# A change to a kernel

A Trainium2 kernel in raw Bass. Each change is traced through the code before it is run; then its result is given, and at the end why.

## The inputs

From the reference program:

~~~python
kernel_name = 'mk_decoder_preln_d1_seqx_r4_4fdc66'
~~~

The reference program's inputs, by name, type and shape:

~~~text
x: float32 [16, 256, 256]
ctx_1024: float32 [16, 77, 256]
L0_attn_W: float32 [256, 768]
L0_xattn_Wq: float32 [256, 256]
L0_xattn_bq: float32 [256]
L0_xattn_Wk: float32 [256, 256]
L0_xattn_bk: float32 [256]
L0_xattn_Wv: float32 [256, 256]
L0_xattn_bv: float32 [256]
L0_ffn_Wfc_s: float32 [256, 1024]
L0_ffn_bfc_s: float32 [1024]
L0_ffn_Wproj_s: float32 [1024, 256]
L0_ffn_bproj_s: float32 [256]
L0_ffn_Wr: float32 [256, 8]
L0_ffn_Wfc: float32 [8, 256, 1024]
L0_ffn_bfc: float32 [8, 1024]
L0_ffn_Wproj: float32 [8, 1024, 256]
L0_ffn_bproj: float32 [8, 256]
~~~

## The kernel

This version passes the check below. Parts that the changes do not touch are left out, as marked.

~~~python
from contextlib import ExitStack
import concourse.bass as bass
from concourse import mybir
F32 = mybir.dt.float32
F16 = mybir.dt.float16
I32 = mybir.dt.int32
U32 = mybir.dt.uint32
ALU = mybir.AluOpType
ACT = mybir.ActivationFunctionType
AX = mybir.AxisListType
ds = bass.ds
P = 128
LN_EPS = 1e-5
ATTN_EPS = 1e-6
W_SCALE = 256.0
A_SCALE = 16.0
UNSCALE = 1.0 / (W_SCALE * A_SCALE)
LAG = 4
SLOTS = 4
def decoder_layer(nc, x, ctx_in, attn_w, wq_in, bq_in, wk_in, bk_in, wv_in, bv_in,
                  fc_s, bfc_s, proj_s, bproj_s, wr_in, fc, bfc, proj, bproj, out):
    B, S, D = x.shape
    CK = ctx_in.shape[1]
    E, _, H = fc.shape
    T = B * S
    TB = S // P
    TILES = T // P
    DK = D // P
    FC = H // P
    BLK = S
    NSH = T // BLK
    NRT = 2 * T // BLK + E - 1
    NBLK = NSH + NRT
    ROW = D + E + 1
    HALVES = 2 * (E + 1)
    SCALE = float(D) ** -0.5 / (A_SCALE * A_SCALE)
    assert 2 * E == NSH
    PADS = 3
    PAD_STEPS = NRT // PADS
    assert NRT % 4 == 3 and NRT % PADS == 0 and PAD_STEPS == B - 3
    assert S == 256 and D == 256 and H == 1024 and CK <= P
    rows_dram = nc.dram_tensor("rows_by_expert", [NRT * BLK, ROW], F32).ap()
    rows16_dram = rows_dram.bitcast(F16).rearrange("(n r) w -> n r w", r=BLK)[:, :, 0:2 * D]
    x2_dram = nc.dram_tensor("x2_residual", [T, D], F32).ap()
    def tiles_of(ap, b):
        return ap.rearrange("(b t p) n -> b p t n", t=TB, p=P)[ds(b, 1)].rearrange("b p t n -> p (b t) n")
    out_rows = out.rearrange("b s d -> (b s) d")
    x_rows = x.rearrange("b s d -> (b s) d")
    with ExitStack() as stack:
        def sb(name, shape, dt):
            return stack.enter_context(nc.sbuf_tensor(name, shape, dt))
        def pb(name, shape, dt=F32):
            return stack.enter_context(nc.psum_tensor(name, shape, dt))
        def sem(name):
            return stack.enter_context(nc.semaphore(name))
        w1 = sb("w1_parts", [P, HALVES * 2048], F16)
        w2 = sb("w2_parts", [P, HALVES * 2048], F16)
        rows = sb("rows", [P, TILES, ROW], F32)
        rows16 = rows[:, :, :].bitcast(F16)
        rows_i = rows[:, :, :].bitcast(I32)
        stage1 = sb("stage_w1", [P, 1024], F32)
        stage2 = sb("stage_w2", [P, 4, 256], F32)
        ident = sb("ident", [P, P], F32)
        earlier = sb("earlier", [P, P], F16)
        ones16 = sb("ones16", [P, P], F16)
        NB1 = (E + 1) * FC
        bias_cols = sb("bias_columns", [P, NB1 + 2 * DK], F32)
        bq = bias_cols[:, NB1:NB1 + DK]
        bk = bias_cols[:, NB1 + DK:NB1 + 2 * DK]
        stats = sb("stats", [P, 3, TB, 6], F32)
        mv = sb("mean_var", [P, 3, TB, 2], F32)
        var_eps = sb("var_eps", [P, 3 * TB], F32)
        minus_half = sb("minus_half", [P, 3 * TB], F32)
        carrier = sb("wait_carrier", [P, 1], F32)
        rstd = sb("rstd", [P, 3 * TB], F32)
        nmax = sb("nmax", [P, TB], F32)
        nbias = sb("nbias", [P, TB], F32)
        psum_p = sb("p_sum", [P, TB], F32)
        rinv = sb("rinv", [P, TB], F32)
        zden = sb("z_den", [P, TB], F32)
        zinv = sb("z_inv", [P, TB], F32)
        lg = sb("logits", [P, TB, E], F32)
        max8 = sb("max8", [P, TB, 8], F32)
        max8_at = sb("max8_at", [P, TB, 8], U32)
        top = sb("top_values", [P, TILES, 2], F32)
        top_f = sb("top_experts", [P, TILES, 2], F32)
        dest = sb("dest_rows", [P, 2, TILES], I32)
        blk_expert = sb("block_expert", [P, NRT], I32)
        MW = ROW - D
        FW = MW * TB + 512 + 1024 + 512 + 1024 + 1024 + 256
        fbuf = sb("expert_buffers", [P, FW], F32)
        at = [0]
        def cut(n):
            at[0] += n
            return fbuf[:, at[0] - n:at[0]]
# ... lines 96 to 104 left out
        def words(w, first, halves):
            return w[:, first * 2048:(first + halves) * 2048].bitcast(F32)
# ... lines 107 to 109 left out
        def lend(n, pattern=None, **dims):
            for r in regions:
                if r[2] - r[1] >= n:
                    r[1] += n
                    ap = r[0][:, r[1] - n:r[1]]
                    return ap.rearrange(pattern, **dims) if pattern else ap
            raise ValueError("no room")
# ... lines 117 to 141 left out
        wr16 = lend(DK * E).bitcast(F16).rearrange("p (k l n) -> p k l n", k=DK, l=2)
        pad_row = lend(ROW)
        bias_rows = lend(P)
        wq = xn[1]
# ... lines 146 to 152 left out
        def scratch(n):
            route[0][1] += n
            return scratch_words[:, route[0][1] - n:route[0][1]]
        TE = TILES * E
        def te(ap):
            return ap.rearrange("p (t e) -> p t e", e=E)
# ... lines 159 to 162 left out
        iota_i = scratch(TE).bitcast(I32)
        dlog = scratch(TILES)
        edlog = scratch(TILES)
        gden = scratch(TILES)
        g1 = scratch(TILES)
        g2 = scratch(TILES)
        totals = scratch(TE).rearrange("p (e t) -> p e t", e=E)
        keep = scratch(TE).rearrange("p (e t) -> p e t", e=E)
# ... lines 171 to 173 left out
        chosen = te(scratch(TE))
        dest_f = scratch(2 * TILES).rearrange("p (j t) -> p j t", j=2)
        nblk_i = scratch(E).bitcast(I32)
        nblk_i2 = scratch(E).bitcast(I32)
# ... lines 178 to 208 left out
        for name in ("proj_loaded0 proj_loaded1 proj_hi proj_lo const_loaded x_loaded ctx_loaded w1_loaded w2_loaded "
# ... lines 210 to 218 left out
                     "route_step route_iota exp_gate counts_done picked_ready routed rows_sent "
                     "up_done gelu_done g_hi g_ready down_done y_read y_ready "
                     "meta_taken carried meta_loaded xT_loaded0 xT_loaded1 x2blk_loaded b2_loaded "
                     "y_stored0 y_stored1 y_added").split():
            s[name] = sem(name)
        block = stack.enter_context(nc.Block())
        def live(b):
            return not isinstance(b, int) or 0 <= b < B
        def got(eng, name, b):
            eng.wait_ge(s[name], b + 1)
        def got_if(eng, name, b):
            if isinstance(b, int):
                b = min(b, B - 1)
                if b < 0:
                    return
            eng.wait_ge(s[name], b + 1)
        def apart(eng):
            eng.wait_ge(s["ones_set"], 1)
        def steps(eng, step, first, end):
            for i in range(-2, first):
                step(i)
            with eng.Fori(first, end) as i:
                step(i)
            for i in range(end, B + LAG + 1):
                step(i)
        def half_of(i):
            return 2 * E + i if isinstance(i, int) and i in (0, 1) else None
        def stream(eng, body):
            body(0, 0, False, None)
            for G in range(1, NSH):
                body(G, G % 2, False, "shared")
            body(NSH, 0, True, "shared", slot=0, nth=1)
            for n in range(1, NRT):
                body(NSH + n, n % 2, True, "routed", slot=n % SLOTS, nth=n // 2 + 1)
        def is_last(G):
            return isinstance(G, int) and G == NBLK - 1
        def next_kind(G, routed):
            if is_last(G):
                return None
            return "routed" if routed or (isinstance(G, int) and G == NSH - 1) else "shared"
# ... lines 259 to 261 left out
        def _(sp):
            def load(dst, src):
                sp.dma_start(dst, src).then_inc(s["const_loaded"], 16)
            sp.dma_start(rows[:, 0:TB, 0:D], tiles_of(x_rows, 0)).then_inc(s["x_loaded"], 16)
            for k in range(DK):
                rows_k = slice(k * P, (k + 1) * P)
                sp.dma_start(flat_stage[k][:, 0:3 * D], attn_w[rows_k, :]).then_inc(s[f"proj_loaded{k}"], 16)
            load(wq, wq_in.rearrange("(k p) n -> p k n", p=P))
            load(wk, wk_in.rearrange("(k p) n -> p k n", p=P))
            load(wv, wv_in.rearrange("(k p) n -> p k n", p=P))
            load(wr, wr_in.rearrange("(k p) n -> p k n", p=P))
            load(bias_rows[0:E * FC, :], bfc.rearrange("e (c p) -> (e c) p", p=P))
            load(bias_rows[E * FC:NB1, :], bfc_s.rearrange("(c p) -> c p", p=P))
            load(bias_rows[NB1:NB1 + DK, :], bq_in.rearrange("(k p) -> k p", p=P))
            load(bias_rows[NB1 + DK:NB1 + 2 * DK, :], bk_in.rearrange("(k p) -> k p", p=P))
            load(bv, bv_in.rearrange("(a n) -> a n", a=1).broadcast_to([P, D]))
            w1_shared = fc_s.rearrange("(k p) f -> k p f", p=P)
            w2_shared = proj_s.rearrange("(h c p) n -> h p c n", p=P, c=4)
            def load_half(half, before):
                shared = isinstance(half, int) and half >= 2 * E
                a = w1_shared[half - 2 * E] if shared else w1_half[ds(half, 1)].rearrange("a p f -> p (a f)")
                c = w2_shared[half - 2 * E] if shared else w2_half[ds(half, 1)].rearrange("a p c n -> p (a c) n")
                sp.wait_ge(s["w1_lo"], before)
                sp.dma_start(stage1[:, :], a).then_inc(s["w1_loaded"], 16)
                sp.wait_ge(s["w2_lo"], before)
                sp.dma_start(stage2[:, :, :], c).then_inc(s["w2_loaded"], 16)
            def turn_norm(n, b):
                got(sp, f"lo{n + 1}_ready", b)
                got_if(sp, "q_done" if n == 0 else "scores_done", b - 1)
                sp.dma_start_transpose(xnT[n].rearrange("p t l k n -> p (t l k) n"),
                                       halves16[n].rearrange("p t l n -> p (t l n)")).then_inc(s[f"turned{n + 1}"], 16)
            def step(i):
                if isinstance(i, int) and i == 0:
                    sp.wait_ge(s["proj_lo"], 1)
                if (half := half_of(i)) is not None:
                    load_half(half, half - 2 * E)
                if live(i - 2):
                    turn_norm(1, i - 2)
                if live(i - 4):
                    b = i - 4
                    got(sp, "lo3_ready", b)
                    got_if(sp, "logits_done", b - 1)
                    for t in range(TB):
                        sp.dma_start_transpose(store[:, ds(b, 1), t].rearrange("p b l k n -> p (b l k) n"),
                                               rows16[:, ds(b * TB + t, 1), 0:2 * D].rearrange("p a n -> p (a n)"))\
                            .then_inc(s["turned3"], 16)
                if live(i + 1):
                    turn_norm(0, i + 1)
                b = i + 3
                if (isinstance(b, int) and 1 <= b < B) or not isinstance(b, int):
                    sp.wait_ge(s["x_loaded"], b * 16)
                    sp.dma_start(rows[:, ds(b * TB, TB), 0:D], tiles_of(x_rows, b)).then_inc(s["x_loaded"], 16)
                if not isinstance(i, int) or 1 <= i <= PAD_STEPS:
                    n = i - 1
                    sp.dma_start(rows_dram.rearrange("(n q p) w -> n p q w", p=P, q=PADS * TB)[ds(n, 1)]
                                 .rearrange("n p q w -> p (n q) w"),
                                 pad_row.rearrange("p (q w) -> p q w", q=1).broadcast_to([P, PADS * TB, ROW]))\
                        .then_inc(s["pads_stored"], 16)
                if live(i - 1):
                    b = i - 1
                    sp.wait_ge(s["ctxT_done"], b)
                    sp.dma_start(ctx_sb[0:CK, :], ctx_in[ds(b, 1)].rearrange("b s d -> s (b d)"))\
                        .then_inc(s["ctx_loaded"], 16)
                if live(i - 3):
                    b = i - 3
                    got(sp, "x2_ready", b)
                    sp.wait_ge(s["x2_stored"], b * 16)
                    sp.dma_start(tiles_of(x2_dram, b), rows[:, ds(b * TB, TB), 0:D])\
                        .then_inc(s["x2_stored"], 16)
            sp.wait_ge(s["pow_set"], 4)
            for i in range(-2, B + LAG + 1):
                step(i)
            sp.wait_ge(s["logits_done"], B)
            sp.wait_ge(s["pads_stored"], PAD_STEPS * 16)
            def load_b2(G, e):
                sp.wait_ge(s["y_read"], G)
                src = bproj_s.rearrange("(a n) -> a n", a=1) if isinstance(e, int) else bproj[ds(e, 1)]
                sp.dma_start(b2blk, src.broadcast_to([P, D])).then_inc(s["b2_loaded"], 16)
            def finish_shared(G, parity):
                got(sp, "y_ready", G)
                sp.dma_start(tiles_of(out_rows, G), ybuf[parity]).then_inc(s[f"y_stored{parity}"], 16)
            def shared_block(G, parity):
                if isinstance(G, int) and G == 0:
                    sp.wait_ge(s["x2_stored"], B * 16)
                else:
                    sp.wait_ge(s["y_ready"], G)
                sp.dma_start(x2blk, tiles_of(x2_dram, G)).then_inc(s["x2blk_loaded"], 16)
                load_b2(G, E)
                if not (isinstance(G, int) and G == 0):
                    finish_shared(G - 1, 1 - parity)
            for G in range(NSH - 1):
                load_half(G, G + 2)
                shared_block(G, G % 2)
            load_half(NSH - 1, NSH + 1)
            sp.wait_ge(s["rows_sent"], 2 * TILES * 16)
            def load_rows(n):
                sp.wait_ge(s["meta_taken"], n)
                sp.dma_start(meta, tiles_of(rows_dram, n)[:, :, D:ROW]).then_inc(s["meta_loaded"], 16)
            def load_xT(n, parity):
                if not (isinstance(n, int) and n < 2):
                    sp.wait_ge(s["up_done"], FC * (n + (NSH - 1)))
                sp.dma_start_transpose(xT[parity].rearrange("p l k n -> p (l k) n"),
                                       rows16_dram[ds(n, 1)].rearrange("a r w -> (a r) w")).then_inc(s[f"xT_loaded{parity}"], 16)
            def expert_of(n):
                return sp.value_load(blk_expert[0:1, ds(n, 1)], min_val=0, max_val=E - 1)
            load_rows(0)
            shared_block(NSH - 1, (NSH - 1) % 2)
# ... lines 369 to 375 left out
                for c in range(2):
                    load_xT(2 * j + (2 + c), c)
                    load_b2(2 * j + (1 + c + NSH), expert_of(2 * j + (1 + c)))
                    if c == 0:
                        load_rows(2 * j + 3)
                    else:
                        load_rows(2 * j + 4)
            load_xT(NRT - 1, (NRT - 1) % 2)
            load_b2(NRT - 2 + NSH, expert_of(NRT - 2))
            load_b2(NRT - 1 + NSH, expert_of(NRT - 1))
        @block.gpsimd
        def _(pool):
            pool.memset(minus_half[:, :], -0.5)
            pool.memset(pad_row, 0.0).then_inc(s["pow_set"], 1)
            pool.memset(ident[:, :], 0.0).then_inc(s["pow_set"], 1)
            pool.memset(earlier[:, :], 1.0).then_inc(s["pow_set"], 1)
            pool.wait_ge(s["pow_set"], 2)
            pool.affine_select(out=ident[:, :], in_=ident[:, :], compare_op=ALU.not_equal, fill=1.0,
                               base=0, pattern=[[-1, P]], channel_multiplier=1).then_inc(s["ident_set"], 1)
            pool.memset(pad_row.bitcast(I32)[:, ROW - 1:ROW], T).then_inc(s["pow_set"], 1)
            pool.wait_ge(s["pow_set"], 3)
            pool.affine_select(out=earlier[:, :], in_=earlier[:, :], compare_op=ALU.is_gt, fill=0.0,
                               base=0, pattern=[[1, P]], channel_multiplier=-1).then_inc(s["ident_set"], 1)
            def convert_lo(half, before):
                pool.wait_ge(s["w1_hi"], before + 1)
                pool.tensor_tensor(w1[:, ds(half * 2048 + 1024, 1024)], stage1[:, :], w1[:, ds(half * 2048, 1024)],
                                   ALU.subtract).then_inc(s["w1_lo"], 1)
            def step(i):
                if (half := half_of(i)) is not None:
                    convert_lo(half, half - 2 * E)
                if not isinstance(i, int) or i < B + LAG - 1:
                    pool.wait_ge(s["var_ready"], i + 3)
                    pool.tensor_tensor(rstd[:, :], var_eps[:, :], minus_half[:, :], ALU.pow)\
                        .then_inc(s["rstd_ready"], 1)
            steps(pool, step, LAG, B)
            pool.wait_ge(s["logits_done"], B)
            pool.wait_ge(s["lo3_ready"], B)
            pool.iota(iota_i, [[0, TILES], [1, E]], base=0, channel_multiplier=0).then_inc(s["route_iota"], 1)
            pool.iota(iota_blk_i, [[1, NRT]], base=0, channel_multiplier=0).then_inc(s["route_iota"], 1)
            pool.memset(keep, 1.0).then_inc(s["route_iota"], 1)
            pool.memset(ones_e, 1.0)
            pool.wait_ge(s["route_iota"], 3)
            pool.memset(keep[:, :, 0:1], 0.0).then_inc(s["route_iota"], 1)
            pool.iota(rows_i[:, :, ROW - 1], [[P, TILES]], base=0, channel_multiplier=1)\
                .then_inc(s["route_iota"], 1)
            pool.wait_ge(s["route_iota"], 5)
            pool.wait_ge(s["routed"], 1)
            pool.wait_ge(s["pads_stored"], PAD_STEPS * 16)
            for t in range(TILES):
                for j in range(2):
                    pool.indirect_dma_start(
                        out=rows_dram, out_offset=bass.IndirectOffsetOnAxis(ap=dest[:, j, t:t + 1].bitcast(U32), axis=0),
                        in_=rows[:, t, :], in_offset=None).then_inc(s["rows_sent"], 16)
            last_token = pool.to_reg(T - 1)
            def add_block(n, slot):
                pool.wait_ge(s["y_ready"], n + (NSH + 1))
                pool.wait_ge(s["carried"], n)
                if isinstance(n, int) and n == 0:
                    for parity in range(2):
                        pool.wait_ge(s[f"y_stored{parity}"], NSH // 2 * 16)
                else:
                    pool.wait_ge(s["y_added"], n * (16 * TB))
                pool.tensor_tensor(carrier[:, :], minus_half[:, 0:1], minus_half[:, 0:1], ALU.add)\
                    .then_inc(s["carried"], 1)
                for t in range(TB):
                    pool.indirect_dma_start(
                        out=out_rows, out_offset=bass.IndirectOffsetOnAxis(ap=token[slot][:, t:t + 1].bitcast(U32), axis=0),
                        in_=ybuf[slot % 2][:, t, :], in_offset=None, bounds_check=last_token, oob_is_err=False,
                        compute_op=ALU.add).then_inc(s["y_added"], 16)
            add_block(0, 0)
            with pool.Fori(0, (NRT - 3) // SLOTS) as j:
                for c in range(SLOTS):
                    add_block(SLOTS * j + (1 + c), (1 + c) % SLOTS)
            for n in range(NRT - 2, NRT):
                add_block(n, n % SLOTS)
            pool.wait_ge(s["y_added"], NRT * TB * 16)
        @block.scalar
        def _(act):
            def copy(dst, src, name):
                act.activation(dst, src, ACT.Copy).then_inc(s[name], 1)
            def convert_w1(half, before):
                act.wait_ge(s["w1_loaded"], (before + 1) * 16)
                act.activation(w1[:, ds(half * 2048, 1024)], stage1[:, :], ACT.Copy, scale=W_SCALE)
                act.activation(stage1[:, :], stage1[:, :], ACT.Copy, scale=W_SCALE).then_inc(s["w1_hi"], 1)
            def convert_w2(half, before):
                act.wait_ge(s["w2_loaded"], (before + 1) * 16)
                act.activation(w2[:, ds(half * 2048, 1024)], flat_stage[1], ACT.Copy, scale=W_SCALE)\
                    .then_inc(s["w2_hi"], 1)
            def high(n, b):
                got(act, f"xn{n + 1}_ready", b)
                if not (isinstance(b, int) and b == 0):
                    act.wait_ge(s[f"turned{n + 1}"], 16 * b)
                act.activation(halves16[n][:, :, 0, :], xn[n], ACT.Copy, scale=A_SCALE).then_inc(s[f"hi{n + 1}_ready"], 1)
            def step(i):
                if live(i - 1):
                    got(act, "state_done", i - 1)
                    copy(state, bank_st[:, :, 0:D + 1], "state_copied")
                if live(i - 2):
                    high(1, i - 2)
                half = half_of(i)
                if half is not None:
# ... lines 477 to 491 left out
                if half is not None:
                    convert_w2(half, half - 2 * E)
                if live(i):
                    got(act, "kv_done", i)
                    got_if(act, "kfeat_ready", i - 1)
                    act.activation(expk, bank_kv[:, :, 0:D], ACT.Exp, scale=UNSCALE).then_inc(s["expk_ready"], 1)
                    got_if(act, "state_done", i - 1)
                    act.activation(kfeat, bank_kv[:, :, 0:D], ACT.Relu, scale=UNSCALE).then_inc(s["reluk_ready"], 1)
                    act.activation(vones[:, :, 0:D], bank_kv[:, :, D:2 * D], ACT.Copy, scale=UNSCALE)\
                        .then_inc(s["v_copied"], 1)
                if live(i - 3):
                    got(act, "pT_done", i - 3)
                    got_if(act, "pv_done", i - 4)
                    copy(probT[0:CK, :], pT_ps[0:CK, :], "pT_copied")
                if live(i + 1) and not (isinstance(i, int) and i == -1):
                    high(0, i + 1)
                if live(i):
                    got(act, "q_done", i)
                    got_if(act, "qfeat_ready", i - 1)
                    act.activation(expq, qps, ACT.Exp, scale=UNSCALE).then_inc(s["expq_ready"], 1)
                    got_if(act, "attn_done", i - 1)
                    act.activation(qfeatT, qps, ACT.Relu, scale=UNSCALE).then_inc(s["reluq_ready"], 1)
                if live(i - 2):
                    got(act, "ctxT_done", i - 2)
                    copy(ctxT, ctxT_ps, "ctxT_copied")
                if isinstance(i, int) and i == 0:
                    act.wait_ge(s["biasT_done"], 1)
                    copy(bias_cols[:, :], biasT_ps, "bias_ready")
                    act.wait_ge(s["wkT_done"], 1)
                    copy(wkT, wT_ps[0], "wkT_copied")
                    act.wait_ge(s["wqT_done"], 1)
                    copy(wqT, wT_ps[1], "wqT_copied")
                    act.activation(wr16[:, :, 0, :], wr, ACT.Copy, scale=W_SCALE).then_inc(s["wr_hi"], 1)
                if isinstance(i, int) and i == 1:
                    act.wait_ge(s["fold_done"], 1)
                    act.activation(fold, fold_ps, ACT.Copy, scale=A_SCALE)
                    act.wait_ge(s["cols_done"], 1)
                    act.activation(fold_cols, cols_ps, ACT.Copy, scale=A_SCALE).then_inc(s["fold_ready"], 1)
                    act.wait_ge(s["fold_ready"], 1)
                if live(i - 2):
                    got(act, "k2v2_done", i - 2)
                    for m in range(DK):
                        act.activation(key16[:, m, 0, :], k2T_ps[:, m, :], ACT.Identity, bias=key_bias[:, m:m + 1])
                    act.activation(row16[0:1, 0, :], row_ps[0:1, :], ACT.Identity, bias=row_bias[0:1, :])\
                        .then_inc(s["key_hi"], 1)
            high(0, 0)
            for k in range(DK):
                act.wait_ge(s[f"proj_loaded{k}"], 16)
                act.activation(proj16[:, k, 0, :], flat_stage[k][:, 0:3 * D], ACT.Copy, scale=W_SCALE)\
                    .then_inc(s["proj_hi"], 1)
            steps(act, step, LAG + 1, B - 1)
            act.wait_ge(s["route_step"], 1)
            act.activation(edlog, dlog, ACT.Exp).then_inc(s["exp_gate"], 1)
            def convert_last(half, w, stage, loaded, done):
                act.wait_ge(s[loaded], (HALVES - 2 * E + half + 1) * 16)
                act.activation(w[:, half * 2048:half * 2048 + 1024], stage, ACT.Copy, scale=W_SCALE).then_inc(s[done], 1)
            def body(G, parity, routed, before, at_start=False, slot=0, prior=None, nth=None):
                e = E
                if routed:
                    e = act.value_load(blk_expert[0:1, ds(G - NSH, 1)], min_val=0, max_val=E - 1)
                for f in range(FC):
                    got(act, "up_done", FC * G + f)
                    if not (isinstance(G, int) and FC * G + f < 2):
                        act.wait_ge(s["g_ready"], FC * G + (f - 1))
                    bias = bias_cols[:, ds(e * FC + f, 1)]
                    act.activation(g32[f % 2], hid[f % 2][:, 0:BLK], ACT.Gelu_apprx_tanh, bias=bias,
                                   scale=UNSCALE).then_inc(s["gelu_done"], 1)
                    if isinstance(G, int) and G < NSH:
                        if f == 2:
                            convert_last(G, w1, stage1[:, :], "w1_loaded", "w1_hi")
                        elif f == 4:
                            convert_last(G, w2, flat_stage[1], "w2_loaded", "w2_hi")
            act.wait_ge(s["logits_done"], B)
            stream(act, body)
        @block.vector
        def _(dve):
            route_count = [0]
            def chain(op, name, count, own=False):
                op.then_inc(s[name], 1)
                if own:
                    apart(dve)
                dve.wait_ge(s[name], count)
            def layer_norm(n, b):
                got_if(dve, f"hi{n + 1}_ready", b - 1)
                if n == 1 and isinstance(b, int) and b == 0:
                    dve.wait_ge(s["cols_done"], 1)
                for t in range(TB):
                    r = rows[:, ds(b * TB + t, 1), 0:D].rearrange("p a n -> p (a n)")
                    op = dve.tensor_scalar(xn[n][:, t, :], r, mv[:, n, t, 0:1],
                                           rstd[:, n * TB + t:n * TB + t + 1], ALU.subtract, ALU.mult)
                op.then_inc(s[f"xn{n + 1}_ready"], 1)
            def low(n, b):
                got(dve, f"hi{n + 1}_ready", b)
                dve.scalar_tensor_tensor(halves16[n][:, :, 1, :], xn[n], A_SCALE, halves16[n][:, :, 0, :],
                                         ALU.mult, ALU.subtract).then_inc(s[f"lo{n + 1}_ready"], 1)
            def split_w2(half, before):
                dve.wait_ge(s["w2_hi"], before + 1)
                dve.scalar_tensor_tensor(w2[:, ds(half * 2048 + 1024, 1024)], flat_stage[1], W_SCALE,
                                         w2[:, ds(half * 2048, 1024)], ALU.mult, ALU.subtract).then_inc(s["w2_lo"], 1)
            def step(i):
                if live(i - 5):
                    got(dve, "logits_done", i - 5)
# ... lines 594 to 649 left out
                        r = rows[:, ds(b * TB + t, 1), 0:D].rearrange("p a n -> p (a n)")
                        op = dve.scalar_tensor_tensor(r, bank_st[:, t, 0:D], zinv[:, t:t + 1], r, ALU.mult, ALU.add)
                    op.then_inc(s["x1_ready"], 1)
                if live(i):
                    got(dve, "reluq_ready", i)
                    dve.scalar_tensor_tensor(qfeatT, expq, 1.0, qfeatT, ALU.min, ALU.add).then_inc(s["qfeat_ready"], 1)
                if live(i - 3):
                    b = i - 3
                    got(dve, "rinv_ready", b)
                    got(dve, "pv_done", b)
                    for t in range(TB):
                        r = rows[:, ds(b * TB + t, 1), 0:D].rearrange("p a n -> p (a n)")
                        op = dve.scalar_tensor_tensor(r, pv_ps[:, t, :], rinv[:, t:t + 1], r, ALU.mult, ALU.add)
                    op.then_inc(s["x2_ready"], 1)
                norms = [(n, b) for n, b in ((0, i + 2), (1, i - 1), (2, i - 3)) if live(b)]
                if norms:
                    for n, b in norms:
                        apart(dve)
                        if n == 0:
                            dve.wait_ge(s["x_loaded"], (b + 1) * 16)
                        else:
                            got(dve, "x1_ready" if n == 1 else "x2_ready", b)
                        for t in range(TB):
                            r = rows[:, ds(b * TB + t, 1), 0:D].rearrange("p a n -> p (a n)")
                            op = dve.bn_stats(stats[:, n, t, :], r)
                    chain(op, "sums_step", i + 3, own=True)
                    for n, b in norms:
                        for t in range(TB):
                            op = dve.bn_aggr(mv[:, n, t, :], stats[:, n, t, :])
                    chain(op, "stats_step", i + 3)
                    dve.tensor_scalar(var_eps[:, :].rearrange("p (n t) -> p n t", n=3), mv[:, :, :, 1], LN_EPS, None,
                                      ALU.add).then_inc(s["var_ready"], 1)
                if live(i - 2):
                    b = i - 2
                    got(dve, "key_hi", b)
                    for m in range(DK):
                        dve.scalar_tensor_tensor(key16[:, m, 1, :], k2T_ps[:, m, :], key_bias[:, m:m + 1],
                                                 key16[:, m, 0, :], ALU.add, ALU.subtract)
                    dve.scalar_tensor_tensor(row16[0:1, 1, :], row_ps[0:1, :], row_bias[0:1, :], row16[0:1, 0, :],
                                             ALU.add, ALU.subtract).then_inc(s["key_ready"], 1)
                    dve.tensor_tensor(v2[0:CK, :], v2_ps[0:CK, :], bv[0:CK, :], ALU.add).then_inc(s["v2_ready"], 1)
                if isinstance(i, int) and i == 1:
                    dve.wait_ge(s["wr_hi"], 1)
                    dve.scalar_tensor_tensor(wr16[:, :, 1, :], wr, W_SCALE, wr16[:, :, 0, :], ALU.mult, ALU.subtract)\
                        .then_inc(s["wr_ready"], 1)
            dve.memset(mv[:, :, :, :], 1.0)
            dve.memset(vones[:, :, D:D + 1], 1.0)
            dve.memset(sixteen, A_SCALE).then_inc(s["sixteen_set"], 1)
            dve.memset(ones16[:, :], 1.0).then_inc(s["ones_set"], 1)
            dve.wait_ge(s["ones_set"], 1)
            steps(dve, step, LAG + 2, B - 2)
            def then(op):
                route_count[0] += 1
                chain(op, "route_step", route_count[0])
            def over_e(ap):
                return ap.rearrange("p (t a) -> p t a", a=1).broadcast_to([P, TILES, E])
            dve.wait_ge(s["top_ready"], B)
            then(dve.tensor_tensor(dlog, top[:, :, 1], top[:, :, 0], ALU.subtract))
            dve.wait_ge(s["route_iota"], 4)
            dve.tensor_copy(iota_te.rearrange("p t e -> p (t e)"), iota_i)
            then(dve.tensor_copy(iota_blk, iota_blk_i))
            for j in range(2):
                op = dve.tensor_tensor(hot[j], iota_te, top_f[:, :, j:j + 1].broadcast_to([P, TILES, E]), ALU.is_equal)
            then(op)
            dve.tensor_tensor(picked.rearrange("p (t e) -> p t e", e=E), hot[0], hot[1], ALU.add)\
                .then_inc(s["picked_ready"], 1)
            def route(part):
                if part == 0:
                    dve.wait_ge(s["exp_gate"], 1)
                    then(dve.tensor_scalar(gden, edlog, 1.0, None, ALU.add))
                    then(dve.reciprocal(g1, gden))
                elif part == 1:
                    then(dve.tensor_tensor(g2, g1, edlog, ALU.mult))
                    dve.tensor_tensor(gated, hot[0], over_e(g1), ALU.mult)
                elif part == 2:
                    then(dve.tensor_tensor(chosen, hot[1], over_e(g2), ALU.mult))
                    then(dve.tensor_tensor(rows[:, :, D:D + E], gated, chosen, ALU.add))
                elif part == 3:
                    dve.wait_ge(s["counts_done"], 1)
                    then(dve.tensor_copy(totals, count_ps[:, 1, :].rearrange("p (t e) -> p e t", e=E)))
                elif part == 4:
                    then(dve.tensor_tensor_scan(upto.rearrange("p e t -> p (e t)"), keep.rearrange("p e t -> p (e t)"),
                                                totals.rearrange("p e t -> p (e t)"), 0.0, ALU.mult, ALU.add))
                elif part == 5:
                    then(dve.tensor_scalar(nblk_i, upto[:, :, TILES - 1], float(BLK - 1), None, ALU.add))
                    then(dve.tensor_scalar(nblk_i2, nblk_i, BLK.bit_length() - 1, None, ALU.logical_shift_right))
                    then(dve.tensor_copy(nblk, nblk_i2))
                elif part == 6:
                    then(dve.tensor_tensor_scan(blk_end, ones_e, nblk, 0.0, ALU.mult, ALU.add))
                    then(dve.tensor_tensor(first_row, blk_end, nblk, ALU.subtract))
                elif part == 7:
                    dve.tensor_tensor(base, upto, totals, ALU.subtract)
                elif part == 8:
                    then(dve.tensor_tensor(past, iota_blk.rearrange("p (n a) -> p n a", a=1).broadcast_to([P, NRT, E]),
                                           blk_end.rearrange("p (a e) -> p a e", a=1).broadcast_to([P, NRT, E]),
                                           ALU.is_ge))
                elif part == 9:
                    then(dve.tensor_reduce(blk_f, past, AX.X, ALU.add))
                    dve.tensor_scalar(blk_expert[:, :], blk_f, float(E - 1), None, ALU.min)
                elif part == 10:
                    then(dve.scalar_tensor_tensor(
                        base, first_row.rearrange("p (e a) -> p e a", a=1).broadcast_to([P, E, TILES]), float(BLK),
                        base, ALU.mult, ALU.add))
                elif part == 11:
# ... lines 754 to 762 left out
            def evacuate(G, parity, shared, prior=None):
                dve.wait_ge(s["down_done"], FC * (G + 1))
                dve.wait_ge(s["b2_loaded"], 16 * (G + 1))
                if not (isinstance(G, int) and G == 0):
# ... lines 767 to 785 left out
            def split_last(half, w, stage, ready, done, chunk):
                dve.wait_ge(s[ready], HALVES - 2 * E + half + 1)
                cols = slice(chunk * 512, chunk * 512 + 512)
                op = dve.scalar_tensor_tensor(w[:, half * 2048 + 1024:half * 2048 + 2048][:, cols], stage[:, cols], W_SCALE,
                                              w[:, half * 2048:half * 2048 + 1024][:, cols], ALU.mult, ALU.subtract)
                if chunk == 1:
                    op.then_inc(s[done], 1)
            def body(G, parity, routed, before, at_start=False, slot=-1, prior=None, nth=None):
                for f in range(FC):
                    c = FC * G + f
                    got(dve, "gelu_done", c)
                    if not (isinstance(c, int) and c < 4):
                        dve.wait_ge(s["down_done"], c - 3)
# ... lines 799 to 825 left out
        def _(pe):
            def tile(t):
                return slice(t * P, (t + 1) * P)
            PASSES = ((0, 0), (0, 1), (1, 0))
            def transpose_weight(dst, w):
                for k in range(DK):
                    for m in range(DK):
                        op = pe.transpose(dst[:, m, tile(k)], w[:, k, tile(m)], ident[:, :])
                return op
            def fold_weights():
# ... lines 836 to 850 left out
                op.then_inc(s["cols_done"], 1)
            def step(i):
                if live(i - 1):
                    b = i - 1
# ... lines 855 to 911 left out
                        for m in range(DK):
                            op = pe.matmul(bank_st[:, t, 0:D + 1], qfeatT[:, m, tile(t)], state[:, m, :],
                                           start=m == 0, stop=m == DK - 1)
                    op.then_inc(s["attn_done"], 1)
                if live(i - 2):
                    b = i - 2
                    pe.wait_ge(s["ctx_loaded"], (b + 1) * 16)
                    got_if(pe, "pT_copied", b - 1)
                    if isinstance(b, int) and b == 0:
                        pe.wait_ge(s["fold_ready"], 1)
                    for k in range(DK):
                        op = pe.transpose(ctxT_ps[:, k, :], ctx_sb[0:CK, tile(k)], ident[0:CK, 0:CK])
                    op.then_inc(s["ctxT_done"], 1)
                if live(i - 3):
                    b = i - 3
                    got(pe, "pT_copied", b)
                    if isinstance(b, int) and b == 0:
                        pe.wait_ge(s["bias_ready"], 1)
                    got_if(pe, "x2_ready", b - 1)
                    for t in range(TB):
                        op = pe.matmul(pv_ps[:, t, :], probT[0:CK, tile(t)], v2[0:CK, :], start=True, stop=True)
                    op.then_inc(s["pv_done"], 1)
                if live(i - 2):
                    b = i - 2
                    got(pe, "ctxT_copied", b)
                    for m in range(DK):
                        for k in range(DK):
                            pe.matmul(k2T_ps[:, m, :], fold[:, k, tile(m)], ctxT[:, k, :], start=k == 0, stop=k == DK - 1)
                    for k in range(DK):
                        pe.matmul(row_ps[0:1, :], row_cols[:, k:k + 1], ctxT[:, k, :], start=k == 0, stop=k == DK - 1)
                    for k in range(DK):
                        op = pe.matmul(v2_ps[0:CK, :], ctxT[:, k, :], wv[:, k, :], start=k == 0, stop=k == DK - 1)
                    op.then_inc(s["k2v2_done"], 1)
                if isinstance(i, int) and i == 1:
                    fold_weights()
                if live(i - 4):
                    b = i - 4
                    pe.wait_ge(s["turned3"], 16 * TB * (b + 1))
                    if isinstance(b, int) and b == 0:
                        pe.wait_ge(s["wr_ready"], 1)
                    got_if(pe, "logits_copied", b - 1)
                    for t in range(TB):
                        for k in range(DK):
                            for a, c in PASSES:
                                op = pe.matmul(lg_ps[:, t, :],
                                               store[:, ds(b, 1), t, a, k, :].rearrange("p b n -> p (b n)"),
                                               wr16[:, k, c, :], start=(k, a, c) == (0, 0, 0),
                                               stop=(k, a, c) == (DK - 1, 1, 0))
                    op.then_inc(s["logits_done"], 1)
            pe.wait_ge(s["ident_set"], 1)
            steps(pe, step, LAG + 1, B)
            def up(G, parity, e, f):
                c = FC * G + f
                if not (isinstance(c, int) and c < 2):
                    pe.wait_ge(s["gelu_done"], c - 1)
                for k in range(DK):
                    w_hi, w_lo = (w1[:, ds(e * 4096 + (k * 2048 + part * 1024 + f * P), P)] for part in range(2))
                    if isinstance(G, int) and G < NSH:
                        out_f = hid[f % 2][:, 0:BLK].rearrange("p (t n) -> p t n", t=TB)
                        x_hi, x_lo = (store[:, G, :, l, k, :] for l in range(2))
                    else:
                        out_f = hid[f % 2][:, 0:BLK]
                        x_hi, x_lo = (xT[parity][:, l, k, :] for l in range(2))
                    pe.matmul(out_f, w_hi, x_hi, start=k == 0, stop=False)
                    pe.matmul(out_f, w_hi, x_lo, start=False, stop=False)
                    op = pe.matmul(out_f, w_lo, x_hi, start=False, stop=k == DK - 1)
                op.then_inc(s["up_done"], 1)
            def down(G, parity, e, f):
                c = FC * G + f
                got(pe, "g_ready", c)
                if f == 0 and not (isinstance(G, int) and G < 2):
                    pe.wait_ge(s["y_read"], G - 1)
                g = gs[f % 4]
                w_hi, w_lo = (w2[:, ds(e * 4096 + ((f // 4) * 2048 + part * 1024 + (f % 4) * 256), D)] for part in range(2))
                for t in range(TB):
                    y = ysum[parity][:, t, :]
                    pe.matmul(y, g[:, 0, tile(t)], w_hi, start=f == 0 and t == 0, stop=False, skip_group_check=True)
                    pe.matmul(y, g[:, 0, tile(t)], w_lo, start=False, stop=False, skip_group_check=True)
                    op = pe.matmul(y, g[:, 1, tile(t)], w_hi, start=False, stop=f == FC - 1, skip_group_check=True)
                op.then_inc(s["down_done"], 1)
            held = [E]
            def body(G, parity, routed, before, at_start=False, slot=0, prior=None, nth=None):
                def expert_of(n):
                    return pe.value_load(blk_expert[0:1, ds(n, 1)], min_val=0, max_val=E - 1)
                if isinstance(G, int) and G == NSH:
                    pe.wait_ge(s["routed"], 1)
                    pe.wait_ge(s["w1_lo"], HALVES)
                e = expert_of(G - NSH) if routed else E
                if before != "routed":
                    e_before = E
                else:
                    e_before = expert_of(G - (NSH + 1)) if at_start else held[0]
                held[0] = e
                for f in range(FC):
                    if f == 0 and routed:
                        pe.wait_ge(s[f"xT_loaded{parity}"], 16 * nth)
                    if f == 2 and isinstance(G, int) and G == NSH:
                        pe.wait_ge(s["w2_lo"], HALVES)
                    up(G, parity, e, f)
                    if f >= 2:
                        down(G, parity, e, f - 2)
                    elif before is not None:
                        down(G - 1, 1 - parity, e_before, FC - 2 + f)
                    if f == 1 and isinstance(G, int) and G == 0:
                        pe.wait_ge(s["logits_copied"], B)
# ... lines 1017 to 1022 left out
                if is_last(G):
                    for f in range(FC - 2, FC):
                        down(G, parity, e, f)
            pe.wait_ge(s["x1_ready"], B)
# ... lines 1027 to 1029 left out
_INS = ['x', 'ctx_1024', 'L0_attn_W', 'L0_xattn_Wq', 'L0_xattn_bq', 'L0_xattn_Wk', 'L0_xattn_bk', 'L0_xattn_Wv',
        'L0_xattn_bv', 'L0_ffn_Wfc_s', 'L0_ffn_bfc_s', 'L0_ffn_Wproj_s', 'L0_ffn_bproj_s', 'L0_ffn_Wr',
        'L0_ffn_Wfc', 'L0_ffn_bfc', 'L0_ffn_Wproj', 'L0_ffn_bproj']
def kernel(**inputs):
# ... lines 1034 to 1038 left out
    for name in _INS:
        a = np.ascontiguousarray(inputs[name])
        arrays["in_" + name] = a
        args.append(nc.dram_tensor("in_" + name, a.shape, mybir.dt.from_np(a.dtype), kind="ExternalInput").ap())
    out = nc.dram_tensor("out", inputs["x"].shape, F32, kind="ExternalOutput").ap()
# ... lines 1044 to 1047 left out
~~~

## The check

Each version is built for the chip and then run in the instruction-level simulator with its race detector on. The run must end, and the outputs must be finite and agree with the reference within bounds. A version can fail by a data race, a semaphore race, a deadlock, NaN or inf, wrong values, a read of memory that it has not written, or a refusal by the build. The simulator fills memory that was never written with NaN and refuses most reads of bytes that still belong to an earlier tile.

## Change 1, to the kernel above

~~~diff
--- before.py
+++ after.py
@@ -314,8 +314,8 @@
                 if not isinstance(i, int) or 1 <= i <= PAD_STEPS:
                     n = i - 1
                     sp.dma_start(rows_dram.rearrange("(n q p) w -> n p q w", p=P, q=PADS * TB)[ds(n, 1)]
-                                 .rearrange("n p q w -> p (n q) w"),
-                                 pad_row.rearrange("p (q w) -> p q w", q=1).broadcast_to([P, PADS * TB, ROW]))\
+                                 .rearrange("n p q w -> p (n q) w")[:, :, D:ROW],
+                                 pad_row[:, D:ROW].rearrange("p (q w) -> p q w", q=1).broadcast_to([P, PADS * TB, ROW - D]))\
                         .then_inc(s["pads_stored"], 16)
                 if live(i - 1):
                     b = i - 1
~~~

### Trace

1. The diff has one hunk, in `step(i)` on the sync queue. The pad DMA used to write all ROW words of every row of `rows_dram`. It now writes only columns D to ROW-1 (E gate words and one token word), from `pad_row[:, D:ROW]`. The semaphore `pads_stored`, its increment of 16 and the trip count PAD_STEPS are unchanged. The buffers touched are `rows_dram` (DRAM) and `pad_row` (SBUF).

2. Shapes. `rows_dram` is [NRT*BLK, ROW]. The view "(n q p) w -> n p q w" with q = PADS*TB = 6 and p = 128 gives n = NRT*256/768 = NRT/3 = PAD_STEPS. After `ds(n, 1)` and the rearrange it is [128, 6, ROW], and the slice makes it [128, 6, E+1]. The source `pad_row[:, D:ROW]` is [128, E+1], rearranged with q=1 to [128, 1, E+1] and broadcast to [128, 6, E+1]. The shapes agree. A source may repeat by broadcast, and each destination element is named once. The operand is a plain F32 copy on a hardware queue, so it is legal.

3. Source bytes: `pool.memset(pad_row, 0.0)` writes the row, and `pool.memset(pad_row.bitcast(I32)[:, ROW - 1:ROW], T)` writes the token. The sync queue has `sp.wait_ge(s["pow_set"], 4)` before its steps. Both memsets and the two others are counted, so the source is written. This closes.

4. Who writes columns 0 to D-1 of `rows_dram` now? `rows_dram` is a fresh `nc.dram_tensor("rows_by_expert", ...)` with no kind of input. The remaining writer is the indirect scatter: `out=rows_dram, ... in_=rows[:, t, :]`, 2*TILES DMAs of 128 rows, hence 2*T rows in all. With BLK = 256, that is 2*T/256 blocks' worth of rows, while `NRT = 2 * T // BLK + E - 1` blocks exist. At least (E-1)*256 rows receive no token, whatever the routing. Their first D words are written by nobody.

5. Who reads those words? `load_xT` transposes `rows16_dram[ds(n, 1)]`, where `rows16_dram` is the F16 view `[:, :, 0:2 * D]`, that is F32 words 0 to D-1 of each row. The printed calls run for 2j+2, 2j+3 and finally `load_xT(NRT - 1, ...)`; the lines for the first two are among those left out. Block NRT-1 is read for certain.

6. Is block NRT-1 full? Block starts come from `nblk`, the counts plus 255 shifted right by 8, so expert runs are rounded up to whole blocks. The sum of ceilings is at most 2T/256 + E - 1 = NRT, since the counts sum to a multiple of 256. Even if all NRT blocks are in use, the 2T tokens cannot fill them, as the pad slots number (E-1)*256. With fewer used blocks, the tail blocks are wholly pad. Blocks 2 to NRT-1 are read by visible code. Pad rows could sit only in blocks 0 and 1 for no more than 512 of them; E is fixed by `2 * E == NSH`, and NRT = 2*NSH + E - 1 = 5E - 1. NRT % 4 == 3 makes E a multiple of 4, so E is at least 4 and the pads are at least 768. Some pad rows therefore lie in a block that a printed `load_xT` reads.

7. Does a skip or a bound keep unwritten rows out? The reads take whole blocks with no bounds check. The output side has `bounds_check=last_token, oob_is_err=False`, and the pad token T is above T-1, so pad results are never added to `out`. Pad columns in `up` also stay separate: the moving operand is xT, so each row makes its own column of `hid`, and `down` uses `g` as stationary, so each row makes its own output row. Pad garbage would therefore not reach `out` for valid tokens. The gates of pad rows are still zero, but zero times NaN is NaN, in a row that is dropped.

8. Does dropped garbage matter for the check? Memory never written is filled with NaN, and most reads of memory that the version has not written are a failure in themselves. The transposing DMA reads DRAM words that no instruction wrote, before any matmul uses them. Should the read be let through, NaN would go through PE, Gelu and the evacuation, finite only in the dropped sense.

9. Ordering: `pads_stored` is still waited on by pool before the scatter, with `pool.wait_ge(s["pads_stored"], PAD_STEPS * 16)`, and `rows_sent` before the loads. No race arises from narrowing.

10. Weighing. The fault in steps 4 to 6 is certain on every schedule: the transposing load of a routed block reads columns 0 to D-1 of pad rows that nothing has written. A NaN met on the way is the next possible face of the same fault, and wrong values are unlikely since pad tokens are dropped. The forecast is a failure by a read of unwritten memory.

Verdict before the run: it reads memory that it has not written, or goes out of bounds (chance of passing: 10 in 100).

### Result

The version produced NaN or inf.

~~~text
NonfiniteError: rows_by_expert has 108032 nan elements, 82.421875%
~~~

## Why change 1 failed

Another version passed the same check. Against the failing version (the hunks that bear on the fault; 5 others are left out):

~~~diff
--- before.py
+++ after.py
@@ -314,8 +315,8 @@
                 if not isinstance(i, int) or 1 <= i <= PAD_STEPS:
                     n = i - 1
                     sp.dma_start(rows_dram.rearrange("(n q p) w -> n p q w", p=P, q=PADS * TB)[ds(n, 1)]
-                                 .rearrange("n p q w -> p (n q) w")[:, :, D:ROW],
-                                 pad_row[:, D:ROW].rearrange("p (q w) -> p q w", q=1).broadcast_to([P, PADS * TB, ROW - D]))\
+                                 .rearrange("n p q w -> p (n q) w"),
+                                 pad_row.rearrange("p (q w) -> p q w", q=1).broadcast_to([P, PADS * TB, ROW]))\
                         .then_inc(s["pads_stored"], 16)
                 if live(i - 1):
                     b = i - 1
~~~

The fault is in the pad DMA. It now writes only `[:, :, D:ROW]` of each row of `rows_dram`, so only the scatter (`out=rows_dram`, from `rows[:, t, :]`) writes columns 0 to D-1. The scatter covers 2*T rows, while the buffer has NRT*BLK rows, which is (E-1)*256 more. `load_xT` reads whole blocks of `rows16_dram`, 256 rows by 2*D = 512 half words.

The arithmetic fits this read. 108032 / 0.82421875 = 131072 = 256 * 512, one block. 108032 / 512 = 211, so 211 rows were pads and 45 held tokens. The reader is therefore very likely `load_xT`; which block is not named. `load_rows` takes only columns D to ROW-1, which are written.

The rule, from the check and the message, is that unwritten memory holds NaN and a DMA that reads it is refused. In the passing kernel the full-width `pad_row` zeros protected these words. The hunk shown restores them, which is a true initialisation.

On a chip (not run) the pad rows would hold stale DRAM. Each row stays in its own column of `hid` and its own row of `y`, and token T exceeds `last_token`, so `bounds_check=last_token, oob_is_err=False` drops it. The printed code points to an objection of the checker only, though `evacuate` is partly left out.

The trace in hindsight. The cause was right: steps 4 to 6 decided it by setting the 2*T scattered rows against NRT*BLK and the whole-block reads. The message shows the fault as NaN in the source of the read, the face step 10 ranked second.

Recounted: 6 rows per partition, NRT/3 trips, four `pow_set` increments, NRT = 5E - 1, E a multiple of 4, at least 768 pads; all hold.

Step 6 rested on left-out lines with "Blocks 2 to NRT-1 are read by visible code": the header of the loop over j is not printed. Block NRT-1 alone is printed as read, and it holds pads on any routing: if fewer than NRT blocks are used it is wholly pad, and if all are used the (E-1)*256 pads, at most 255 for each expert, leave every expert some, the last one included. The conclusion of step 6 therefore stands without the loop. Step 7 leaned on `evacuate`, partly left out. The result settles that a block with pads is read, 211 of its 256 rows unwritten.

To carry over. When an initialising write to a buffer is narrowed to some columns, count which rows the other writers cover and check whether a later reader takes whole blocks with the dropped columns, even if its results for those rows are discarded.
